# A change to a kernel

A Trainium2 kernel in raw Bass. Each change is traced through the code before it is run; then its result is given, and at the end why.

## The inputs

From the reference program:

~~~python
kernel_name = 'mk_gnn_resnorm_d1_gnn_r8_07de26'
~~~

The reference program's inputs, by name, type and shape:

~~~text
x: float32 [12500, 64]
src: int32 [400000]
dst: int32 [400000]
L0_gnn_w_lin: float32 [64, 64]
L0_gnn_b_lin: float32 [64]
L0_gnn_enc_in_w: float32 [64, 192]
L0_gnn_enc_in_b: float32 [192]
L0_gnn_enc_out_w: float32 [64, 64]
L0_gnn_enc_out_b: float32 [64]
L0_gnn_enc_ff_w: float32 [64, 64]
L0_gnn_enc_ff_b: float32 [64]
L0_gnn_pma_lin_w: float32 [64, 64]
L0_gnn_pma_lin_b: float32 [64]
L0_gnn_pma_seed: float32 [1, 64]
L0_gnn_pma_in_w: float32 [64, 192]
L0_gnn_pma_in_b: float32 [192]
L0_gnn_pma_out_w: float32 [64, 64]
L0_gnn_pma_out_b: float32 [64]
L0_gnn_pma_ff_w: float32 [64, 64]
L0_gnn_pma_ff_b: float32 [64]
L0_gnn_dec_in_w: float32 [64, 192]
L0_gnn_dec_in_b: float32 [192]
L0_gnn_dec_out_w: float32 [64, 64]
L0_gnn_dec_out_b: float32 [64]
L0_gnn_dec_ff_w: float32 [64, 64]
L0_gnn_dec_ff_b: float32 [64]
~~~

## The kernel

This version passes the check below. Parts that the changes do not touch are left out, as marked.

~~~python
from contextlib import ExitStack
import concourse.bass as bass
from concourse import mybir
ALU = mybir.AluOpType
ACT = mybir.ActivationFunctionType
F32 = mybir.dt.float32
I32 = mybir.dt.int32
BF16 = mybir.dt.bfloat16
U8 = mybir.dt.uint8
AX_X = mybir.AxisListType.X
P = 128
D = 64
DEG = 32
QUADS = P // DEG
OCT = 8
PAIRS = OCT // 2
OCTS_PER_IT = P // (QUADS * OCT)
RING = 8
MASKED = -3.0e38
FLT_MAX = 3.4028234663852886e38
EPS = 1e-5
SAMPLES = 1250
SAMPLE_TILES = 25
ROW = 3 * D
CHUNK = 4
STAGED = 16
DIRECT = 4
FILLED = 4
DIRECT_BUFFER = (0, 1, 2, 3)
PERIOD = 16
L_SCORES = 1
L_SOFTMAX = 2
L_NORM = 3
L_ATTEND = 4
L_H2 = 4
L_FF = 4
L_PMA = 4
L_BACK = 5
L_MASK2 = 8
L_SEED = 8
L_SEED_T = 9
L_WEIGHTS = 10
L_POOL = 11
L_DEC1 = 12
L_DEC2 = 13
L_OUT = 14
L_Y = 15
AT_SEARCH = -6
AT_STRETCH = -8
AT_SHIFT = -4
AT_ROWS = -15
AT_ACT_ROWS = -21
ACT_FIRST = 2 * PERIOD // 4
ACT_STEPS = range(-19, -6)
class Step:
    def __init__(self, group, at, octets):
        self.group, self.at, self.looped, self.octets = group, at, not isinstance(group, int), octets
    def octet(self, lag):
        n = self.group * PERIOD + (self.at - lag)
        return n if self.looped else min(n, self.octets)
    def batch(self, lag):
        return self.group * (PERIOD // 2) + (self.at - lag) // 2
    def iteration(self, lag):
        return self.group * (PERIOD // 4) + (self.at - lag) // 4
    def round(self, lag):
        return self.group * (PERIOD // RING) + (self.at - lag) // RING
    def period(self, lag):
        return self.group + (self.at - lag) // PERIOD
    def slot(self, lag, n):
        return (self.at - lag) % n
    def has(self, lag):
        return self.looped or 0 <= self.at - lag < self.octets
    def has_batch(self, lag):
        return (self.at - lag) % 2 == 0 and (self.looped or 0 <= self.at - lag < self.octets)
    def has_iteration(self, lag):
        return (self.at - lag) % 4 == 0 and (self.looped or 0 <= self.at - lag < self.octets)
def wait(eng, sem, count):
    if isinstance(count, int) and count <= 0:
        return
    eng.wait_ge(sem, count)
def wait_apart(eng, sem, count, passed):
    if isinstance(count, int) and count <= 0:
        return
    eng.wait_ge(sem, count)
    if not isinstance(count, int):
        eng.sem_inc(passed, 1)
def gnn_kernel(nc, a, out):
    x, src, dst = a["x"], a["src"], a["dst"]
    w = {k[len("L0_gnn_"):]: v for k, v in a.items() if k.startswith("L0_gnn_")}
    N, E = x.shape[0], src.shape[0]
    ITS = -(-N // P)
    NPAD = ITS * P
    LAST = N - (ITS - 1) * P
    FULL = ITS - 1
    CHUNKS = -(-ITS // CHUNK)
    FILLS = 2 * FILLED
    OCTETS = -(-N // (QUADS * OCT))
    STRIDE = E // SAMPLES
    WIN = STRIDE + DEG
    WIN_BYTES = 2 * WIN * 4
    assert x.shape[1] == D and SAMPLES * STRIDE == E and STRIDE % DEG == 0 and WIN < 512 and ITS % 2 == 0
    SAMPLE_ROWS = SAMPLES // SAMPLE_TILES
    assert (SAMPLES - 1) // 16 * 16 == SAMPLES - 2 and ITS - (CHUNKS - 1) * CHUNK == 2 and CHUNKS > STAGED
    assert STAGED * CHUNK * ROW == RING * OCT * ROW
    BITS = 9
    SHIFTS = 6
    FILL_AFTER = (24, 24, 24, 24, 24)
    ITEMS = [item for c in range(CHUNKS)
             for item in [("chunk", c)] + [("fill", f) for f, at in enumerate(FILL_AFTER) if at == c]]
    AHEAD = len(ITEMS)
    ITEMS += [("fill", f) for f in range(len(FILL_AFTER), FILLS)]
    def pairs_in(i):
        kind, n = ITEMS[i]
        return (min((n + 1) * CHUNK, ITS) - n * CHUNK) // 2 if kind == "chunk" else CHUNK // 2
    def place_of(i):
        kind, n = ITEMS[i]
        return n if kind == "fill" or n < STAGED else STAGED // 2 + (n - STAGED) % (STAGED // 2)
    def kept_from(i):
        kind, n = ITEMS[i]
        return n if kind == "fill" else n - STAGED // 2 if n >= STAGED else None
    def tiles_of(octet):
        if not isinstance(octet, int):
            return OCT
        return min(max(-(-N // QUADS) - octet * OCT, 0), OCT)
    LOOP_FROM = L_Y + 1
    GROUPS = (OCTETS - LOOP_FROM) // PERIOD - 1
    LOOP_TO = LOOP_FROM + PERIOD * GROUPS
    END = OCTETS + L_Y
    EARLY = (LOOP_TO - 1 - L_Y) // OCTS_PER_IT + 1
    NORM_PARTS = 7
    PARTS = [(EARLY * i // NORM_PARTS, EARLY * (i + 1) // NORM_PARTS) for i in range(NORM_PARTS)] + [(EARLY, ITS)]
    assert LOOP_TO + 1 + 2 * NORM_PARTS < END
    with ExitStack() as ctx:
        def sb(name, shape, dt=F32):
            return ctx.enter_context(nc.sbuf_tensor(name, shape, dt))
        def sem(name):
            return ctx.enter_context(nc.semaphore(name))
        win_table = nc.dram_tensor("win_table", (SAMPLES, 2 * WIN), I32).ap()
        win_bytes = win_table.rearrange("r n -> (r n)").unsqueeze(0).bitcast(U8)
        table = nc.dram_tensor("node_table", (N, ROW), F32).ap()
        gathered = sb("gathered", [P, RING, OCT * ROW])
# ... lines 142 to 156 left out
        count_turned = sb("count_turned", [P, DEG])
        count_slot = sb("count_slot", [P, ITS * DEG])
        rows = sb("rows", [P, ITS, D])
        count_seed = sb("count_seed", [P, ITS, QUADS])
        empty2 = sb("empty2", [P, P])
        scores2 = sb("scores2", [P, P])
# ... lines 163 to 173 left out
        decr = sb("decr", [D, P])
        stats = sb("stats", [P, ITS, 6])
        nonempty = sb("nonempty", [P, ITS])
        lnv = sb("lnv", [P, 5, ITS])
        ident = sb("ident", [P, P])
        fold = consts[:, 0:P]
# ... lines 180 to 182 left out
        iota_j = sb("iota_j", [P, DEG])
        node_f = sb("node_f", [P, ITS])
        eps = sb("eps", [P, 1])
        wtab = sb("wtab", [P, ROW])
# ... lines 187 to 196 left out
        wqT2, wkT2_, wvT2, wo2, wkT2, wide, wv23 = (
            borrowed[:, i * D:(i + 2) * D].rearrange("p (a b) -> p a b", a=2) for i in range(10, 24, 2))
        cols = sb("cols", [P, 24])
        COLS = ["b_lin", "ff_b", "pma_b", "seed", "bq2", "bk2", "bv2", "bo2", "bff2", "bv3", "bo3", "bff3",
                "qs", "b1", "b3", "c2", "bv1", "bo1", "bq1", "q_b"]
        col = {n: i for i, n in enumerate(COLS)}
        def c_(n, rows_=D):
            return cols[0:rows_, col[n]:col[n] + 1]
        samples = sb("samples", [P, SAMPLES])
        sample_f = lnv[0:SAMPLE_ROWS, 0, 0:SAMPLE_TILES]
        sample_diag = xp_rows[0:SAMPLE_ROWS, :, :].rearrange("p s n -> p (s n)")[
            :, 24 * D:24 * D + SAMPLES].rearrange("p (k r) -> p k r", k=SAMPLE_TILES)
        ones = pool_part[0:SAMPLE_ROWS, 0:P]
        flags = [sb(f"flags{i}", [P, n], BF16) for i, n in enumerate((SAMPLES, WIN, WIN))]
        odd_turned = sb("odd_turned", [P, 4, DEG], I32)
        win_row = sb("win_row", [P, 4])
        win_idx = sb("win_idx", [P, 4], I32)
        win_first = sb("win_first", [P, DIRECT])
        win_elem = sb("win_elem", [P, DIRECT], I32)
        windows = sb("windows", [P, 4, 2 * WIN + DEG], I32)
        sample_i = windows[0:SAMPLE_ROWS, 2, 0:SAMPLE_TILES]
        node_i = windows[:, 3, 0:ITS]
        iota_ji = windows[:, 3, ITS:ITS + DEG]
        below = sb("below", [P, 1])
        below_i = sb("below_i", [P, 1], I32)
        upto = sb("upto", [P, 1])
        below_bits = sb("below_bits", [P, BITS], I32)
        bit_of = sb("bit_of", [P, BITS], I32)
        count = sb("count", [P, 4, 1])
        count_quad = sb("count_quad", [P, 4, QUADS])
        staged = gathered[:, :, :].rearrange("p s n -> p (s n)").rearrange("p (c n) -> p c n", c=STAGED)
        turned = qT[:, 0:2, 0:2 * P]
        x_slots = hT[:, RING // 2:RING, :].rearrange("p s n -> p (s n)")
        ps = ctx.enter_context(nc.psum_tensor("ps", [P, 8, 512], F32))
        B_Q, B_HX, B_S, B_AV, B_FF, B_POOL, B_SEED = 0, 1, 2, 4, 5, 6, 7
        ps_scores = ps[:, B_S:B_S + 2, :].rearrange("p o n -> p (o n)").rearrange("p (o n) -> p o n", o=2)[:, :, 0:256]
        ps_slots = ps_scores.rearrange("p o (t j) -> p o t j", j=DEG)
        ps_iota = ps[:, B_S, 256:256 + DEG]
        ps_seed = ps[:, B_SEED, 0:P]
        ps_seedT = ps[:, B_POOL, P:2 * P]
        ps_fin = ps[:, B_POOL, 2 * P:3 * P]
        psf = ps[:, :, :].rearrange("p b n -> p (b n)")
        ps_samples = psf[:, 5 * 512:5 * 512 + SAMPLES]
        ps_counts = ps[:, B_S + 1, 256:256 + QUADS + 1]
        w_in = sem("w_in")
        w_first = sem("w_first")
        w_tab = sem("w_tab")
        w_tab_pe = sem("w_tab_pe")
        samples_in = sem("samples_in")
        samples_ps = sem("samples_ps")
        samples_sb = sem("samples_sb")
        table_in = sem("table_in")
        out_done = sem("out_done")
        pool_cst = sem("pool_cst")
        pool_zero = sem("pool_zero")
        dve_zero = sem("dve_zero")
        parts_zero = sem("parts_zero")
        dve_chain = sem("dve_chain")
        prep = sem("prep")
        prep_pe = sem("prep_pe")
        sampled = sem("sampled")
        pieces_ok = sem("pieces_ok")
        win_idx_ready = sem("win_idx_ready")
        win_first_ok = sem("win_first_ok")
        win_elem_ready = sem("win_elem_ready")
        x_turned = sem("x_turned")
        x_copied = sem("x_copied")
        tab_ps = sem("tab_ps")
        tab_even = sem("tab_even")
        tab_odd = sem("tab_odd")
        tab_out = [sem(f"tab_out{i}") for i in range(-(-CHUNKS // 4))]
        x_got = [sem(f"x_got{i}") for i in range(FILLS)]
        samples_read = sem("samples_read")
        x_in = [sem(f"x_in{i}") for i in range(6)]
        win_in = [sem(f"win_in{i}") for i in range(4)]
        odd_in = [[sem(f"odd_in{b}{q}") for q in range(QUADS)] for b in range(3)]
        act_in = [sem(f"act_in{q}") for q in range(QUADS)]
        act_idx_ok = sem("act_idx_ok")
        act_turned_ready = sem("act_turned_ready")
# ... lines 276 to 296 left out
        xp_sb = sem("xp_sb")
        back_ps = sem("back_ps")
        back_sb = sem("back_sb")
        seed_ps = sem("seed_ps")
        mask_ok = sem("mask_ok")
        s_sb = sem("s_sb")
        s_top = sem("s_top")
        s_diff = sem("s_diff")
        p_exp = sem("p_exp")
        p_sum = sem("p_sum")
        p_share = sem("p_share")
        p_norm = sem("p_norm")
        p_diag = sem("p_diag")
        m2_cmp = sem("m2_cmp")
        m2_ok = sem("m2_ok")
        s2_sb = sem("s2_sb")
        s2_top = sem("s2_top")
        s2_diff = sem("s2_diff")
        p2_exp = sem("p2_exp")
        p2_sum = sem("p2_sum")
        p2_share = sem("p2_share")
        p2_norm = sem("p2_norm")
        seedT_ps = sem("seedT_ps")
        weights2_ok = sem("weights2_ok")
        pool_ps = sem("pool_ps")
        pool_own = sem("pool_own")
        pooled_ok = sem("pooled_ok")
        fin_ps = sem("fin_ps")
        pooledT_ok = sem("pooledT_ok")
        hid1_ok = sem("hid1_ok")
        pvec_ok = sem("pvec_ok")
        hid2_ok = sem("hid2_ok")
        dec_ok = sem("dec_ok")
        decr_ok = sem("decr_ok")
        y_ok = sem("y_ok")
        stats_ok = sem("stats_ok")
        ln_ok = sem("ln_ok")
        ln_std = sem("ln_std")
        ln_inv = sem("ln_inv")
        ln_shifted = sem("ln_shifted")
        normed = sem("normed")
        pe_passed, pool_passed, dve_passed = sem("pe_passed"), sem("pool_passed"), sem("dve_passed")
        sp_passed, act_passed = sem("sp_passed"), sem("act_passed")
        block = ctx.enter_context(nc.Block())
        def gathers_of(s, lag, tiles):
            first = 1 if s.slot(lag, RING) < FILLED else 0
            return s.round(lag) * (16 * OCT) + (16 * tiles - 16 * OCT * first)
        def steps(eng, body):
            for t in range(LOOP_FROM):
                body(Step(0, t, OCTETS))
            with eng.Fori(0, GROUPS) as group:
                for k in range(PERIOD):
                    body(Step(group, LOOP_FROM + k, OCTETS))
            for t in range(LOOP_TO, END + 1):
                body(Step(0, t, OCTETS))
        WEIGHT_LOADS = []
        def vec(name, lo=0, hi=D):
            return w[name][lo:hi].rearrange("(n o) -> n o", o=1)
        def load(dst_ap, src_ap):
            WEIGHT_LOADS.append((dst_ap, src_ap))
        FIRST_LOADS = [(wlin[0:D, :], w["w_lin"]), (wraw, w["enc_in_w"]), (mats["enc_out"][:, :], w["enc_out_w"]),
                       (wlin[D:P, :], w["w_lin"])]
        load(p_in[:, :], w["pma_in_w"])
        load(d_in[:, :], w["dec_in_w"])
        load(mats["p_out"][:, :], w["pma_out_w"])
        load(mats["p_ff"][:, :], w["pma_ff_w"])
        load(mats["d_out"][:, :], w["dec_out_w"])
        load(mats["d_ff"][:, :], w["dec_ff_w"])
        load(c_("b_lin"), vec("b_lin"))
        load(cols[D:P, col["b_lin"]:col["b_lin"] + 1], vec("b_lin"))
        load(c_("bq1"), vec("enc_in_b"))
        load(c_("bv1"), vec("enc_in_b", 2 * D, 3 * D))
        load(c_("bo1"), vec("enc_out_b"))
        load(cols[D:P, col["bo1"]:col["bo1"] + 1], vec("enc_out_b"))
        load(c_("ff_b"), vec("enc_ff_b"))
        load(cols[D:P, col["ff_b"]:col["ff_b"] + 1], vec("enc_ff_b"))
        load(c_("pma_b"), vec("pma_lin_b"))
        load(cols[D:P, col["pma_b"]:col["pma_b"] + 1], vec("pma_lin_b"))
        load(c_("seed"), w["pma_seed"].rearrange("o n -> n o"))
# ... lines 376 to 383 left out
        DIAG_LOADS = [(ff_diag[0:D, 0:D], w["enc_ff_w"]), (ff_diag[D:P, D:P], w["enc_ff_w"]),
                      (pma_diag[0:D, 0:D], w["pma_lin_w"]), (pma_diag[D:P, D:P], w["pma_lin_w"])]
        ALL_WEIGHTS = 16 * (len(WEIGHT_LOADS) + len(DIAG_LOADS))
        POOL_CONSTS = 4
        X_PARTS = [(0, 12), (12, 32), (32, 52), (52, 76), (76, FULL)]
        def part_of(m):
            return sum(1 for lo, _ in X_PARTS if lo <= m) - 1 if m < FULL else len(X_PARTS)
        def by_partition(t):
            return t[0:FULL * P].rearrange("(p m) d -> p m d", m=FULL)
        @block.sync
        def _(sp):
            sp.dma_start(sample_i[:, :], dst.rearrange("(p k n) -> p k n", k=SAMPLE_TILES, n=STRIDE)[:, :, 0],
                         allow_slow_non_contiguous=True).then_inc(samples_in, 16)
            sp.wait_ge(dve_zero, 1)
            sp.dma_start(rows[0:LAST, FULL, :], x[N - LAST:N, :]).then_inc(x_in[len(X_PARTS)], 16)
            for i, (lo, hi) in enumerate(X_PARTS):
                sp.dma_start(rows[:, lo:hi, :], by_partition(x)[:, lo:hi, :]).then_inc(x_in[i], 16)
            sp.wait_ge(dve_zero, 2)
            later = WEIGHT_LOADS + DIAG_LOADS
            for i, (kind, c) in enumerate(ITEMS):
                if kind == "fill":
                    continue
                for d_, s_ in later[c:12 * len(later):12] if c < 12 else []:
                    sp.dma_start(d_, s_).then_inc(w_in, 16)
                sp.wait_ge(tab_even, i + 1)
                sp.wait_ge(tab_odd, i + 1)
                chunk = staged[:, place_of(i), :]
                if c < CHUNKS - 1:
                    sp.dma_start(by_partition(table)[:, c * CHUNK:(c + 1) * CHUNK, :],
                                 chunk.rearrange("p (m n) -> p m n", m=CHUNK)).then_inc(tab_out[c // 4], 16)
                else:
                    sp.dma_start(by_partition(table)[:, FULL - 1, :], chunk[:, 0:ROW]).then_inc(tab_out[c // 4], 16)
                    sp.dma_start(table[N - LAST:N, :], chunk[0:LAST, ROW:2 * ROW]).then_inc(tab_out[c // 4], 16)
# ... lines 417 to 424 left out
            def odd_rows(b, count):
                wait_apart(sp, odd_turned_ready, count, sp_passed)
                for q in range(QUADS):
                    _, at = nc.values_load_multi_w_load_instructions(
                        odd_turned[DEG * q:DEG * q + 1, b, :], engines=(mybir.EngineType.SP,), min_val=0,
                        max_val=(SAMPLES - 1) * WIN_BYTES,
                        skip_runtime_bounds_check_because="a count of the samples, less one, in bytes of a row")
                    for j in range(DEG):
                        sp.dma_start(windows[DEG * q + j:DEG * q + j + 1, 1 + b, 0:2 * WIN].bitcast(U8),
                                     win_bytes[:, bass.ds(at[j], WIN_BYTES)]).then_inc(odd_in[b][q], 16)
            sp.wait_ge(table_in, 64)
            with sp.Fori(0, (ITS - 6) // 4) as turn:
                for k in range(3):
                    odd_rows(k, turn * 3 + k + 1)
            odd_rows(0, (ITS - 6) // 4 * 3 + 1)
            stores = 0
            for part, (lo, end) in enumerate(PARTS):
                sp.wait_ge(normed, part + 1)
                hi = min(end, ITS - 1)
                sp.dma_start(by_partition(out)[:, lo:hi, :], rows[:, lo:hi, :]).then_inc(out_done, 16)
                stores += 1
                if end == ITS:
                    sp.dma_start(out[N - LAST:N, :], rows[0:LAST, ITS - 1, :]).then_inc(out_done, 16)
                    stores += 1
            sp.wait_ge(out_done, 16 * stores)
        @block.gpsimd
        def _(pool):
            nc.gpsimd.iota(node_i[:, 0:FULL], [[1, FULL]], 0, QUADS * FULL).then_inc(pool_cst, 1)
            nc.gpsimd.iota(node_i[:, FULL:ITS], [[1, 1]], FULL * P, QUADS).then_inc(pool_cst, 1)
            nc.gpsimd.iota(iota_ji[:, :], [[1, DEG]], 0, 0).then_inc(pool_cst, 1)
            nc.gpsimd.memset(ident[:, :], 0.0).then_inc(pool_zero, 1)
            pool.wait_ge(pool_zero, 1)
            def one_where_zero(view, pattern, base, mult=1):
                nc.gpsimd.affine_select(out=view, in_=view, compare_op=ALU.not_equal, fill=1.0, base=base,
                                        pattern=pattern, channel_multiplier=mult).then_inc(pool_cst, 1)
            one_where_zero(ident[:, :], [[-1, P]], 0)
            def gather_windows(s):
                wait_apart(pool, win_idx_ready, s.period(AT_STRETCH), pool_passed)
                at = s.slot(AT_STRETCH, PERIOD) // OCTS_PER_IT
                pool.indirect_dma_start(
                    out=windows[:, 0, 0:2 * WIN], out_offset=None, in_=win_table,
                    in_offset=bass.IndirectOffsetOnAxis(ap=win_idx[:, at:at + 1], axis=0)).then_inc(win_in[0], 16)
            def gather_direct(u):
                pool.wait_ge(win_elem_ready, u + 1)
                for c, edges in enumerate((dst, src)):
                    pool.indirect_dma_start(
                        out=windows[:, DIRECT_BUFFER[u], c * WIN:(c + 1) * WIN], out_offset=None,
                        in_=edges.rearrange("(n o) -> n o", o=1),
                        in_offset=bass.IndirectOffsetOnAxis(ap=win_elem[:, u:u + 1], axis=0)).then_inc(win_in[DIRECT_BUFFER[u]], 16)
# ... lines 474 to 478 left out
            for t in range(FILLED * OCT):
                pool.indirect_dma_start(
                    out=x_slots[:, t * D:(t + 1) * D], out_offset=None, in_=x,
                    in_offset=bass.IndirectOffsetOnAxis(ap=idx[:, 0, t:t + 1], axis=0)).then_inc(x_got[t // CHUNK], 16)
            for i in range(len(tab_out)):
                stored = 2 if i == len(tab_out) - 1 else 4
                pool.wait_ge(tab_out[i], 16 * stored)
            def step(s):
# ... lines 487 to 498 left out
                if not s.looped and s.at < FILLED:
                    return
                first = s.slot(0, PERIOD) * OCT
                for t in range(tiles_of(s.octet(0))):
                    pool.indirect_dma_start(
                        out=gathered[:, s.slot(0, RING), t * ROW:(t + 1) * ROW], out_offset=None, in_=table,
                        in_offset=bass.IndirectOffsetOnAxis(
                            ap=idx[:, first // DEG, first % DEG + t:first % DEG + t + 1], axis=0),
                    ).then_inc(g_in[s.slot(0, RING)], 16)
            steps(pool, step)
        @block.tensor
        def _(pe):
            flat = sample_diag[:, :, :].rearrange("p k r -> p (k r)")
            def spread(lo, hi):
                pe.matmul(ps_samples[:, lo:hi], ones, flat[:, lo:hi], start=True, stop=True).then_inc(samples_ps, 1)
            def both(t):
                return t.rearrange("p a b -> p (a b)")
# ... lines 516 to 531 left out
            def turn_x(i):
                kind, n = ITEMS[i]
                wait(pe, x_copied, i - 1)
                if kind == "fill":
                    pe.wait_ge(x_got[n], 16 * CHUNK)
                    for k in range(CHUNK // 2):
                        lo = (CHUNK * n + 2 * k) * D
                        mm = pe.transpose(ps[:, i % 2, k * P:(k + 1) * P], x_slots[:, lo:lo + 2 * D], ident[:, :])
                else:
                    last = min((n + 1) * CHUNK, ITS)
                    for part in sorted({part_of(m) for m in range(n * CHUNK, last)}):
                        pe.wait_ge(x_in[part], 16)
                    for k in range((last - n * CHUNK) // 2):
                        m = n * CHUNK + 2 * k
# ... lines 546 to 592 left out
            def turn(s, c, bank):
                for p in range(PAIRS):
                    lo = 2 * p * ROW + c
                    mm = pe.transpose(ps[:, bank, p * P:(p + 1) * P],
                                      gathered[:, s.slot(0, RING), lo:lo + 2 * ROW - 2:3], ident[:, :])
                return mm
# ... lines 599 to 701 left out
            def fin_op(s, lag, ready, out_, lhs, rhs):
                wait_apart(pe, ready, s.iteration(lag) + 1, pe_passed)
                if rhs is ident:
                    mm = pe.transpose(out_, lhs[:, :], rhs[0:lhs.shape[0], 0:lhs.shape[0]])
                else:
                    mm = pe.matmul(out_, lhs[:, :], rhs[:, :], start=True, stop=True)
                mm.then_inc(fin_ps, 1)
            steps(pe, step)
        @block.scalar
        def _(act):
            def copy(o, i):
                return nc.scalar.activation(o, i, ACT.Copy)
            for d_, s_ in FIRST_LOADS:
                act.dma_start(d_, s_).then_inc(w_first, 16)
            def turned_x(i):
                width = P * pairs_in(i)
                act.wait_ge(x_turned, i + 1)
                wait(act, tab_ps, i - 1)
                copy(turned[:, i % 2, 0:width], ps[:, i % 2, 0:width]).then_inc(x_copied, 1)
            def rows_even(lo, hi):
                turned_x(lo)
                for i in range(lo, hi):
                    if i + 1 < hi:
                        turned_x(i + 1)
                    act.wait_ge(tab_ps, i + 1)
                    if kept_from(i) is not None:
                        act.wait_ge(tab_out[kept_from(i) // 4], 16 * 4)
                    copy(staged[:, place_of(i), :].rearrange("p (k h n) -> p k h n", k=2, h=2)[:, 0:pairs_in(i), 0, :],
                         ps[:, 4 + i % 2, 0:pairs_in(i) * ROW].rearrange("p (k n) -> p k n", k=pairs_in(i))
                         ).then_inc(tab_even, 1)
            rows_even(0, AHEAD)
            rows_even(AHEAD, len(ITEMS))
            PLACES = [(r, i) for r in ACT_STEPS for i in range(3)]
            QUAD_PLACES = [9, 10, 10, 10]
            JOBS = [(q, DEG * i // n, DEG * (i + 1) // n) for q, n in enumerate(QUAD_PLACES) for i in range(n)]
# ... lines 737 to 800 left out
            def deviation(lo, hi, n):
                act.wait_ge(ln_ok, 5 * n)
                nc.scalar.activation(lnv[:, 3, lo:hi], lnv[:, 2, lo:hi], ACT.Sqrt, bias=eps[:, 0:1], scale=1.0
                                     ).then_inc(ln_std, 1)
            steps(act, step)
            deviation(EARLY, ITS, 2)
        @block.vector
        def _(dve):
            V = nc.vector
            chained = [0]
            def link(ins):
                chained[0] += 1
                ins.then_inc(dve_chain, 1)
                dve.wait_ge(dve_chain, chained[0])
            V.memset(rows[:, FULL, :], 0.0).then_inc(dve_zero, 1)
            V.memset(ff_diag[:, :], 0.0)
            V.memset(pma_diag[:, :], 0.0).then_inc(dve_zero, 1)
# ... lines 818 to 821 left out
            for lo, hi in ((0, 12), (12, SAMPLE_TILES)):
                V.tensor_tensor(sample_diag[:, lo:hi, :],
                                ident[0:SAMPLE_ROWS, 0:SAMPLE_ROWS].unsqueeze(1).broadcast_to(
                                    (SAMPLE_ROWS, hi - lo, SAMPLE_ROWS)),
                                sample_f[:, lo:hi].unsqueeze(2).broadcast_to((SAMPLE_ROWS, hi - lo, SAMPLE_ROWS)),
                                ALU.mult).then_inc(samples_sb, 1)
            V.memset(consts[:, :], 0.0)
            V.memset(windows[:, :, 2 * WIN:2 * WIN + DEG], 0)
# ... lines 830 to 842 left out
            PIECES = [(0, 512), (512, 1024), (1024, SAMPLES)]
            def count_piece(i):
                lo, hi = PIECES[i]
                lo = max(lo, 1)
                dve.wait_ge(samples_ps, i + 1)
                V.tensor_scalar(flags[0][:, lo:hi], ps_samples[:, lo:hi], node_f[:, 0:1], None, ALU.is_lt, ALU.add,
                                accum_out=win_row[:, i:i + 1]).then_inc(pieces_ok, 1)
            def element_of_row(u):
                dve.wait_ge(win_first_ok, u + 1)
                V.tensor_scalar(win_elem[:, u:u + 1], win_first[:, u:u + 1], float(STRIDE), float(E - WIN), ALU.mult, ALU.min
                                ).then_inc(win_elem_ready, 1)
            def weights_done(ins, n):
                ins.then_inc(w_tab, 1)
                dve.wait_ge(w_tab, n)
# ... lines 857 to 874 left out
            last = V.tensor_copy(samples[:, :], ps_samples)
            last.then_inc(samples_read, 1)
            dve.wait_ge(samples_read, 1)
            link(V.memset(samples[:, 0:1], -1.0))
# ... lines 879 to 888 left out
            def count_rows(u, h, count):
                V.tensor_scalar(flags[0][:, :], samples[:, :], node_f[:, bass.ds(u, 1)], None, ALU.is_lt, ALU.add,
                                accum_out=win_row[:, h:h + 1]).then_inc(sampled, 1)
                dve.wait_ge(sampled, count)
            def rows_of(s):
# ... lines 894 to 899 left out
                else:
# ... lines 901 to 903 left out
                    wait_apart(dve, odd_idx_ok, n, dve_passed)
                    V.transpose(odd_turned[:, at - 1, :], win_idx[:, at:at + 1].broadcast_to((P, DEG))
                                ).then_inc(odd_turned_ready, 1)
            def act_rows_of(s):
                u = s.iteration(AT_ACT_ROWS)
                n = s.period(AT_ACT_ROWS) - 1
                count_rows(u, 0, u - 1)
                V.tensor_scalar(win_idx[:, 0:1], win_row[:, 0:1], -1.0, float(WIN_BYTES), ALU.add, ALU.mult
                                ).then_inc(act_idx_ok, 1)
                wait_apart(dve, act_idx_ok, n, dve_passed)
                V.transpose(odd_turned[:, 3, :], win_idx[:, 0:1].broadcast_to((P, DEG))).then_inc(act_turned_ready, 1)
            def elements_of(u):
                count_rows(u, u % 2, u)
                V.tensor_scalar(win_first[:, u:u + 1], win_row[:, u % 2:u % 2 + 1], -1.0, None, ALU.add
                                ).then_inc(win_first_ok, 1)
                element_of_row(u)
            def direct_landed(u):
                b = DIRECT_BUFFER[u]
                dve.wait_ge(win_in[b], 32 * DIRECT_BUFFER[0:u + 1].count(b))
            def landed(s):
# ... lines 924 to 931 left out
                elif not s.looped and u < ACT_FIRST:
                    dve.wait_ge(win_in[0], 32 + 16)
                else:
                    for q in range(QUADS):
                        dve.wait_ge(act_in[q], s.period(AT_SEARCH) * (16 * DEG) - 16 * DEG)
                return at
            def count_edges(u, h, buffer):
                dst_win = windows[:, buffer, 0:WIN]
                node = node_f[:, bass.ds(u, 1)]
                V.tensor_scalar(flags[1][:, :], dst_win, node, None, ALU.is_lt, ALU.add, accum_out=below[:, :]
                                ).then_inc(found, 1)
                V.tensor_scalar(flags[2][:, :], dst_win, node, None, ALU.is_le, ALU.add, accum_out=upto[:, :]
                                ).then_inc(found, 1)
                dve.wait_ge(found, u * 2 + 2)
                V.tensor_copy(below_i[:, :], below[:, :]).then_inc(found_int, 1)
                V.tensor_scalar(count[:, h, :], upto[:, :], below[:, :], float(DEG), ALU.subtract, ALU.min
                                ).then_inc(found_int, 1)
                dve.wait_ge(found_int, u * 2 + 2)
                V.tensor_tensor(below_bits[:, :], below_i[:, :].broadcast_to((P, BITS)), bit_of[:, :], ALU.bitwise_and
                                ).then_inc(bits_ok, 1)
                V.tensor_scalar(count_quad[:, h, :], quad_of[:, :], count[:, h, :], None, ALU.mult).then_inc(count_ok, 1)
                V.transpose(count_turned[:, :], count[:, h, :].broadcast_to((P, DEG))).then_inc(bits_ok, 1)
                wait_apart(dve, bits_ok, u * 2 + 2, dve_passed)
                V.tensor_copy(count_slot[:, bass.ds(u * DEG, DEG)], count_turned[:, :])
            def shift(u, buffer, bits):
                src_win = windows[:, buffer, WIN:2 * WIN + DEG]
                for b in bits:
                    far = min((1 << b) - 1, WIN - (1 << b)) + DEG
                    V.copy_predicated(src_win[:, 0:far], below_bits[:, b:b + 1].broadcast_to((P, far)),
                                      src_win[:, 1 << b:(1 << b) + far]).then_inc(shifted, 1)
                    wait_apart(dve, shifted, u * BITS + (BITS - b), dve_passed)
            def index_of(buffer, at):
                src_win = windows[:, buffer, WIN:2 * WIN + DEG]
                V.transpose(idx[:, at, :], src_win[:, 0:DEG]).then_inc(idx_ready, 1)
            def search(u):
                direct_landed(u)
                count_edges(u, u, u)
                shift(u, u, range(BITS - 1, -1, -1))
                index_of(u, u)
            def table_odd(i):
                dve.wait_ge(tab_ps, i + 1)
                if kept_from(i) is not None:
                    dve.wait_ge(tab_out[kept_from(i) // 4], 16 * 4)
                V.tensor_copy(staged[:, place_of(i), :].rearrange("p (k h n) -> p k h n", k=2, h=2)[:, 0:pairs_in(i), 1, :],
                              ps[:, 2 + i % 2, 0:pairs_in(i) * ROW].rearrange("p (k n) -> p k n", k=pairs_in(i))
                              ).then_inc(tab_odd, 1)
# ... lines 978 to 995 left out
            def mark(ins):
                marked[0] += 1
                ins.then_inc(prep, 1)
                dve.wait_ge(prep, marked[0])
# ... lines 1000 to 1007 left out
            V.tensor_tensor(c_("bv1"), ps[0:D, 4, 2:3], c_("bv1"), ALU.add)
            link(V.tensor_scalar(c_("qs"), ps[0:D, 4, 0:1], c_("bq2"), D ** -0.5, ALU.add, ALU.mult))
            mark(V.tensor_copy(wide.rearrange("p a b -> p (a b)"), c_("qs").broadcast_to((D, P))))
            dve.wait_ge(prep_pe, 14)
            V.tensor_tensor(c_("bo1", P), c_("b_lin", P), c_("bo1", P), ALU.add).then_inc(dve_chain, 1)
            chained[0] += 1
            V.tensor_scalar(c_("q_b", P), ps[:, 6, D:D + 1], D ** -0.5, None, ALU.mult)
            V.tensor_copy(seed_u[0:D, 6:7], ps[0:D, 6, 3 * D + 1:3 * D + 2])
            V.tensor_copy(seed_u[D:P, 7:8], ps[D:P, 6, 3 * D + 1:3 * D + 2])
# ... lines 1017 to 1030 left out
            def by_slot(ap):
                return ap.rearrange("p (t j) -> p t j", j=DEG)
            iota_slots = iota_j[:, :].unsqueeze(1).broadcast_to((P, 2, DEG))
            searched = [0]
            def step(s):
                if s.has_iteration(L_Y):
                    y_rows(s)
                if s.has_batch(L_SOFTMAX):
                    n = s.batch(L_SOFTMAX)
                    dve.wait_ge(s_ps, n + 1)
                    V.tensor_tensor(
                        empty[:, :].rearrange("p (o t j) -> p o t j", o=2, j=DEG),
                        ps_iota.unsqueeze(1).unsqueeze(1).broadcast_to((P, 2, OCT, DEG)),
                        count_slot[:, bass.ds(n * 16, 16)].rearrange("p (o t) -> p o t", o=2).unsqueeze(3).broadcast_to(
                            (P, 2, OCT, DEG)), ALU.is_ge).then_inc(mask_ok, 1)
                    if s.has_iteration(L_SOFTMAX):
                        m = s.iteration(L_SOFTMAX)
                        V.tensor_copy(count_seed[:, bass.ds(m, 1), :].rearrange("p m a -> p (m a)"), ps_counts[:, 0:QUADS])
                        V.tensor_scalar(nonempty[:, bass.ds(m, 1)], ps_counts[:, QUADS:QUADS + 1], 0.0, None, ALU.is_gt
                                        ).then_inc(counts_read, 1)
                    dve.wait_ge(mask_ok, n + 1)
                    V.scalar_tensor_tensor(ps_scores, empty[:, :].rearrange("p (h n) -> p h n", h=2), MASKED, ps_scores,
                                           ALU.mult, ALU.add).then_inc(s_sb, 1)
                if s.has_batch(L_NORM):
                    pr = probs[:, s.slot(L_NORM, 4) // 2, :]
# ... lines 1056 to 1059 left out
                if s.has_batch(L_NORM):
                    dve.wait_ge(p_sum, n + 1)
                    V.reciprocal(share[:, :], total[:, :]).then_inc(p_share, 1)
                if s.has_batch(L_NORM):
                    dve.wait_ge(p_share, n + 1)
                    V.tensor_tensor(pr.rearrange("p (h t j) -> p h t j", h=2, j=DEG), ps_slots,
                                    share[:, :].rearrange("p (h t) -> p h t", h=2).unsqueeze(3).broadcast_to(
                                        (P, 2, OCT, DEG)), ALU.mult).then_inc(p_norm, 1)
                if s.has(L_H2):
                    wait(dve, av_ps, s.octet(L_H2 - 1))
                    wait(dve, ff_ps, s.octet(L_H2 + 1))
                    V.scalar_tensor_tensor(h2[:, s.slot(L_H2, 2), :], ps[:, B_AV, :], c_("bo1", P),
                                           hT[:, s.slot(L_H2, RING), :], ALU.add, ALU.add).then_inc(h2_sb, 1)
                if s.has_batch(L_SOFTMAX):
                    n = s.batch(L_SOFTMAX)
                    dve.wait_ge(s_sb, n + 1)
                    V.tensor_reduce(top[:, :].rearrange("p (h t) -> p h t", h=2), ps_slots, AX_X, ALU.max
                                    ).then_inc(s_top, 1)
                if s.has_batch(L_SOFTMAX):
                    dve.wait_ge(s_top, n + 1)
                    V.tensor_tensor(ps_slots, ps_slots,
                                    top[:, :].rearrange("p (h t) -> p h t", h=2).unsqueeze(3).broadcast_to(
                                        (P, 2, OCT, DEG)), ALU.subtract).then_inc(s_diff, 1)
                if s.has_batch(L_NORM):
                    dve.wait_ge(p_norm, n + 1)
                    wait(dve, av_ps, s.octet(L_NORM + 2))
                    to_diagonal(s, pr, 0, QUADS // 2)
                if s.has_iteration(L_WEIGHTS):
                    wait(dve, seedT_ps, s.iteration(L_WEIGHTS) + 1)
                    wait(dve, pool_ps, s.iteration(L_WEIGHTS))
                    V.tensor_tensor(
                        weights2[:, :, :, :],
                        ps_seedT.rearrange("p (c t) -> p c t", c=OCTS_PER_IT)[:, :, 0:OCT].unsqueeze(3).broadcast_to(
                            (P, OCTS_PER_IT, OCT, QUADS)),
                        quad_of[:, :].unsqueeze(1).unsqueeze(1).broadcast_to((P, OCTS_PER_IT, OCT, QUADS)),
                        ALU.mult).then_inc(weights2_ok, 1)
                if s.has_iteration(L_DEC2):
                    m = s.iteration(L_DEC2)
                    wait(dve, fin_ps, m * 6 + 3)
                    V.scalar_tensor_tensor(pvec[:, :], ps_fin[0:D, :], c_("bff2"), hid1[:, :], ALU.add, ALU.max
                                           ).then_inc(pvec_ok, 1)
                if s.has_iteration(L_OUT):
                    out_rows(s)
                part = -1 if s.looped else s.at - (LOOP_TO + 1)
                if part == 0:
                    moments(0, EARLY, 0)
                part = part // 2 - 1 if part % 2 == 0 and part // 2 <= NORM_PARTS else -1
                if part >= 0:
                    norm_shift(part)
                if s.has(L_FF):
                    wait(dve, ff_ps, s.octet(L_FF - 1))
                    wait(dve, pma_ps, s.octet(L_FF + 1))
                    V.scalar_tensor_tensor(xb[:, s.slot(L_FF, 2), :], ps[:, B_FF, :], c_("ff_b", P),
                                           h2[:, s.slot(L_FF, 2), :], ALU.add, ALU.max).then_inc(xb_sb, 1)
                if part >= 0:
                    norm_scale(part)
                if s.has_batch(L_NORM):
                    to_diagonal(s, pr, QUADS // 2, QUADS)
                if s.has_iteration(L_Y):
                    y_stats(s)
                if s.has_iteration(L_MASK2):
                    m = s.iteration(L_MASK2)
                    wait(dve, s2_sb, m)
                    dve.wait_ge(counts_read, m + 1)
                    V.tensor_tensor(empty2[:, :].rearrange("p (a j) -> p a j", j=DEG),
                                    iota_j[:, :].unsqueeze(1).broadcast_to((P, QUADS, DEG)),
                                    count_seed[:, bass.ds(m, 1), :].rearrange("p m a -> p (m a)").unsqueeze(2)
                                    .broadcast_to((P, QUADS, DEG)), ALU.is_ge).then_inc(m2_cmp, 1)
                    dve.wait_ge(m2_cmp, m + 1)
                    V.tensor_scalar(empty2[:, :], empty2[:, :], MASKED, None, ALU.mult).then_inc(m2_ok, 1)
                if s.has_iteration(L_SEED):
                    m = s.iteration(L_SEED)
                    dve.wait_ge(m2_ok, m + 1)
                    dve.wait_ge(seed_ps, s.octet(L_SEED - 4))
                    wait(dve, seedT_ps, m)
                    V.scalar_tensor_tensor(scores2[:, :], ps_seed, c_("c2", P), empty2[:, :], ALU.add, ALU.add
                                           ).then_inc(s2_sb, 1)
                if s.has_iteration(L_SEED):
                    m = s.iteration(L_SEED)
                    dve.wait_ge(s2_sb, m + 1)
                    V.tensor_reduce(top2[:, :], by_slot(scores2[:, :]), AX_X, ALU.max).then_inc(s2_top, 1)
                    dve.wait_ge(s2_top, m + 1)
                    V.tensor_tensor(by_slot(scores2[:, :]), by_slot(scores2[:, :]),
                                    top2[:, :].unsqueeze(2).broadcast_to((P, QUADS, DEG)), ALU.subtract
                                    ).then_inc(s2_diff, 1)
                if s.has_iteration(L_SEED_T):
                    m = s.iteration(L_SEED_T)
                    dve.wait_ge(p2_exp, m + 1)
                    V.tensor_reduce(total2[:, :], by_slot(scores2[:, :]), AX_X, ALU.add).then_inc(p2_sum, 1)
                    dve.wait_ge(p2_sum, m + 1)
                    V.reciprocal(share2[:, :], total2[:, :]).then_inc(p2_share, 1)
                    dve.wait_ge(p2_share, m + 1)
                    V.tensor_tensor(by_slot(scores2[:, :]), by_slot(scores2[:, :]),
                                    share2[:, :].unsqueeze(2).broadcast_to((P, QUADS, DEG)), ALU.mult
                                    ).then_inc(p2_norm, 1)
                if s.has_iteration(L_POOL):
                    m = s.iteration(L_POOL)
                    dve.wait_ge(pool_ps, m + 1)
                    V.tensor_tensor(pool_part[:, :].rearrange("p (t d) -> p t d", d=D),
                                    ps[:, B_POOL, :].rearrange("p (t d) -> p t d", d=D),
                                    tile_of[:, :].unsqueeze(2).broadcast_to((P, OCT, D)), ALU.mult
                                    ).then_inc(pool_own, 1)
                    dve.wait_ge(pool_own, m + 1)
                    wait(dve, fin_ps, m * 6 - 5 if s.looped or m > 0 else 0)
                    V.tensor_reduce(pooled[:, :], pool_part[:, :].rearrange("p (t d) -> p d t", d=D), AX_X, ALU.add
                                    ).then_inc(pooled_ok, 1)
# ... lines 1166 to 1179 left out
                if s.has_iteration(AT_ACT_ROWS) and s.slot(AT_ACT_ROWS, PERIOD) == 0 and (
                        s.looped or s.at >= 4 * ACT_FIRST + AT_ACT_ROWS):
                    act_rows_of(s)
            def to_diagonal(s, pr, first, last):
                for q in range(first, last):
                    lo = DEG * q
                    V.transpose(probs_diag[lo:lo + DEG, s.slot(L_NORM, 4) // 2, :, lo:lo + DEG],
                                pr[lo:lo + DEG, :].rearrange("p (t j) -> p t j", j=DEG)).then_inc(p_diag, 1)
            def out_rows(s):
                m = s.iteration(L_OUT)
                if s.has_iteration(L_WEIGHTS):
                    dve.wait_ge(seedT_ps, s.iteration(L_WEIGHTS) + 1)
                dve.wait_ge(fin_ps, m * 6 + 5)
                V.scalar_tensor_tensor(dec[:, :], ps_fin[0:D, :], c_("bff3"), hid2[:, :], ALU.add, ALU.max
                                       ).then_inc(dec_ok, 1)
                dve.wait_ge(dec_ok, m + 1)
                V.tensor_scalar(decr[:, :], dec[:, :], 0.0, FLT_MAX, ALU.max, ALU.min).then_inc(decr_ok, 1)
            def y_rows(s):
                if s.at == L_Y:
                    for i in range(len(x_in)):
                        dve.wait_ge(x_in[i], 16)
                m = s.iteration(L_Y)
                dve.wait_ge(fin_ps, m * 6 + 6)
                row = rows[:, bass.ds(m, 1), :].rearrange("p m d -> p (m d)")
                V.scalar_tensor_tensor(row, ps_fin[:, 0:D], nonempty[:, bass.ds(m, 1)], row, ALU.mult, ALU.add
                                       ).then_inc(y_ok, 1)
            def y_stats(s):
                m = s.iteration(L_Y)
                row = rows[:, bass.ds(m, 1), :].rearrange("p m d -> p (m d)")
                dve.wait_ge(y_ok, m + 1)
                V.bn_stats(stats[:, bass.ds(m, 1), :].rearrange("p m n -> p (m n)"), row).then_inc(stats_ok, 1)
            def moments(lo, hi, before):
                dve.wait_ge(stats_ok, hi)
                mean, half, var = (lnv[:, i, lo:hi] for i in range(3))
                done = 5 * before
                V.tensor_tensor(mean, stats[:, lo:hi, 1], stats[:, lo:hi, 4], ALU.add).then_inc(ln_ok, 1)
                V.tensor_tensor(half, stats[:, lo:hi, 1], stats[:, lo:hi, 4], ALU.subtract).then_inc(ln_ok, 1)
                V.tensor_tensor(var, stats[:, lo:hi, 2], stats[:, lo:hi, 5], ALU.add).then_inc(ln_ok, 1)
                dve.wait_ge(ln_ok, done + 3)
                V.scalar_tensor_tensor(half, half, D / 4.0, half, ALU.mult, ALU.mult).then_inc(ln_ok, 1)
                V.tensor_scalar(mean, mean, 0.5, None, ALU.mult)
                dve.wait_ge(ln_ok, done + 4)
                link(V.tensor_tensor(var, var, half, ALU.add))
                V.tensor_scalar(var, var, 1.0 / D, None, ALU.mult).then_inc(ln_ok, 1)
            def by_row(part, i):
                lo, hi = PARTS[part]
                return lnv[:, i, lo:hi].unsqueeze(2).broadcast_to((P, hi - lo, D))
            def norm_shift(part):
                lo, hi = PARTS[part]
                if lo in (0, EARLY):
                    first, last = (0, EARLY) if lo == 0 else (EARLY, ITS)
                    dve.wait_ge(ln_std, 1 if lo == 0 else 2)
                    V.reciprocal(lnv[:, 4, first:last], lnv[:, 3, first:last]).then_inc(ln_inv, 1)
                V.tensor_tensor(rows[:, lo:hi, :], rows[:, lo:hi, :], by_row(part, 0), ALU.subtract
                                ).then_inc(ln_shifted, 1)
            def norm_scale(part):
                lo, hi = PARTS[part]
                dve.wait_ge(ln_inv, 1 if lo < EARLY else 2)
                dve.wait_ge(ln_shifted, part + 1)
                V.tensor_tensor(rows[:, lo:hi, :], rows[:, lo:hi, :], by_row(part, 4), ALU.mult).then_inc(normed, 1)
            steps(dve, step)
            moments(EARLY, ITS, 1)
            norm_shift(NORM_PARTS)
            norm_scale(NORM_PARTS)
_OUT = (12500, 64)
def kernel(**inputs):
    import numpy as np
    import concourse.bacc as bacc
    from concourse.bass_utils import run_bass_kernel_spmd
    nc = bacc.Bacc("TRN2", target_bir_lowering=False, num_devices=1)
    arrays, args = {}, {}
    for name, value in inputs.items():
        arr = np.ascontiguousarray(value)
        arrays[f"in_{name}"] = arr
        args[name] = nc.dram_tensor(f"in_{name}", arr.shape, mybir.dt.from_np(arr.dtype), kind="ExternalInput").ap()
    out = nc.dram_tensor("out_rows", _OUT, F32, kind="ExternalOutput").ap()
    gnn_kernel(nc, args, out)
    r = run_bass_kernel_spmd(nc, [arrays], core_ids=[0])
    return r.results[0]["out_rows"]
~~~

## The check

Each version is built for the chip and then run in the instruction-level simulator with its race detector on. The run must end, and the outputs must be finite and agree with the reference within bounds. A version can fail by a data race, a semaphore race, a deadlock, NaN or inf, wrong values, a read of memory that it has not written, or a refusal by the build. The simulator fills memory that was never written with NaN and refuses most reads of bytes that still belong to an earlier tile.

## Change 1, to the kernel above

~~~diff
--- before.py
+++ after.py
@@ -233,6 +233,8 @@
         ps_slots = ps_scores.rearrange("p o (t j) -> p o t j", j=DEG)
         ps_iota = ps[:, B_S, 256:256 + DEG]
         ps_seed = ps[:, B_SEED, 0:P]
+        ps_mean = ps[:, B_S, 256 + DEG:256 + DEG + ITS]
+        ps_inv = ps[:, B_S + 1, 256 + DEG:256 + DEG + ITS]
         ps_seedT = ps[:, B_POOL, P:2 * P]
         ps_fin = ps[:, B_POOL, 2 * P:3 * P]
         psf = ps[:, :, :].rearrange("p b n -> p (b n)")
@@ -1217,26 +1219,26 @@
                 V.tensor_tensor(var, stats[:, lo:hi, 2], stats[:, lo:hi, 5], ALU.add).then_inc(ln_ok, 1)
                 dve.wait_ge(ln_ok, done + 3)
                 V.scalar_tensor_tensor(half, half, D / 4.0, half, ALU.mult, ALU.mult).then_inc(ln_ok, 1)
-                V.tensor_scalar(mean, mean, 0.5, None, ALU.mult)
+                V.tensor_scalar(ps_mean[:, lo:hi], mean, 0.5, None, ALU.mult)
                 dve.wait_ge(ln_ok, done + 4)
                 link(V.tensor_tensor(var, var, half, ALU.add))
                 V.tensor_scalar(var, var, 1.0 / D, None, ALU.mult).then_inc(ln_ok, 1)
-            def by_row(part, i):
+            def by_row(part, values):
                 lo, hi = PARTS[part]
-                return lnv[:, i, lo:hi].unsqueeze(2).broadcast_to((P, hi - lo, D))
+                return values[:, lo:hi].unsqueeze(2).broadcast_to((P, hi - lo, D))
             def norm_shift(part):
                 lo, hi = PARTS[part]
                 if lo in (0, EARLY):
                     first, last = (0, EARLY) if lo == 0 else (EARLY, ITS)
                     dve.wait_ge(ln_std, 1 if lo == 0 else 2)
-                    V.reciprocal(lnv[:, 4, first:last], lnv[:, 3, first:last]).then_inc(ln_inv, 1)
-                V.tensor_tensor(rows[:, lo:hi, :], rows[:, lo:hi, :], by_row(part, 0), ALU.subtract
+                    V.reciprocal(ps_inv[:, first:last], lnv[:, 3, first:last]).then_inc(ln_inv, 1)
+                V.tensor_tensor(rows[:, lo:hi, :], rows[:, lo:hi, :], by_row(part, ps_mean), ALU.subtract
                                 ).then_inc(ln_shifted, 1)
             def norm_scale(part):
                 lo, hi = PARTS[part]
                 dve.wait_ge(ln_inv, 1 if lo < EARLY else 2)
                 dve.wait_ge(ln_shifted, part + 1)
-                V.tensor_tensor(rows[:, lo:hi, :], rows[:, lo:hi, :], by_row(part, 4), ALU.mult).then_inc(normed, 1)
+                V.tensor_tensor(rows[:, lo:hi, :], rows[:, lo:hi, :], by_row(part, ps_inv), ALU.mult).then_inc(normed, 1)
             steps(dve, step)
             moments(EARLY, ITS, 1)
             norm_shift(NORM_PARTS)
~~~

### Trace

1. The diff, hunk by hunk.
 - Views: `ps_mean` is bank `B_S` = 2, columns 288 to 288+ITS. `ps_inv` is bank `B_S + 1` = 3, same columns.
 - `moments`: the halved mean is written to `ps_mean[:, lo:hi]` instead of back to `lnv[:, 0]`.
 - `by_row`: takes a tensor instead of an index into `lnv`.
 - `norm_shift`: the reciprocal writes `ps_inv` instead of `lnv[:, 4]`, and the subtract reads `ps_mean`.
 - `norm_scale`: the multiply reads `ps_inv`. No semaphore, count or wait changes.

2. Sizes. N = 12500 gives ITS = 98, LAST = 84, FULL = 97. The new columns are 288 to 386, inside the bank's 512. In bank 2, `ps_scores` holds 0 to 256 and `ps_iota` 256 to 288. In bank 3, `ps_scores` holds 0 to 256 and `ps_counts` 256 to 261. No printed view used in the steps shares bytes with the new columns. `ps_samples` starts at bank 5.

3. Operand legality. The scalar and reciprocal ops write fp32 to PSUM from the Vector engine, a 4-byte dtype. Each `tensor_tensor` has `rows` in SBUF plus one PSUM input, and one PSUM tensor input is what the engine may take. The broadcast with step 0 in the last dimension has the same shape as before. Nothing here gives the build a reason to refuse.

4. Do the bytes survive PE matmuls with `start=True` in banks 2 and 3? The Trainium skill's PSUM page says that the first matmul of a group clears the written-bits of the bank, not the data. The Vector values in columns 288 to 386 therefore stay, as those of `ps_iota` must. Values are not lost this way.

5. Producers before readers. `ps_mean[:, 0:EARLY]` is written before the linked `var` add, which is waited on through `dve_chain`, and before the fifth `ln_ok`. ACT's `deviation` waits `ln_ok, 5 * n`, and `norm_shift` waits `ln_std`. `ps_inv` carries `ln_inv`, and `norm_scale` waits for it. In `moments`, the only reader of the halved mean is `norm_shift`; `half` and `var` come from `stats`. No unwritten read appears, and later parts 1 to 6 reuse the first part's reciprocal over 0 to EARLY.

6. Schedule with real numbers. OCTETS = ceil(12500/32) = 391. LOOP_FROM = 16. GROUPS = (391 - 16)//16 - 1 = 22. LOOP_TO = 16 + 352 = 368. END = 406. EARLY = (368 - 1 - 15)//4 + 1 = 89. `moments(0, EARLY, 0)` runs at step 369. `norm_shift(part)` and `norm_scale(part)` for parts 0 to 6 run at steps 371, 373, ..., 383. The octets continue to 390, so scores are still being made at all of these steps.

7. Which engines use banks 2 and 3 at step 371? `has_batch(L_NORM)` is true: (371 - 3)/2 = 184. The vector stream waits `p_sum, 185`, makes the reciprocal, waits `p_share, 185`, then reads `ps_slots` and increments `p_norm` to 185. After that, batch 184's scores are no longer needed in PSUM. The next batch, 185 (octets 370 and 371), must be written to the same `ps_scores` by TensorE before the vector stream passes `dve.wait_ge(s_ps, n + 1)` with n = 185 at step 372.

8. Does anything place `norm_shift(0)` on one side of those matmuls? The question is whether the bank-2 read is ordered with the bank-2 score write. After `p_norm` at step 371 the vector stream does the `h2` op, half of `to_diagonal`, any iteration work, then `norm_shift(0)`, whose only printed wait is `ln_std`. The `h2` waits are `av_ps` 368 and `ff_ps` 368 - 1 or nearby, counts about octets near 367. The first wait on batch 185's scores, `s_ps` 186, comes only at step 372, after both normalization ops. So no vector wait puts the score writes first.

9. The other direction: would TensorE hold its score matmuls until the vector read ends? Among the semaphores that could say so are `ln_shifted` and `normed`. Those have printed waits in the vector and sync streams, and the diff adds no TensorE wait. The score part of the tensor `step` is left out. In the unchanged program `norm_shift` touched only SBUF, so the score matmuls had no cause to wait for it. `p_norm` is incremented before `norm_shift(0)` is even issued.

10. Correction to step 8: the exact `ff_ps` count is `s.octet(L_H2 + 1)` = 371 - 5 = 366, and the `av_ps` count is 371 - 3 = 368. Neither concerns the scores of octets 370 or 371, so the conclusion holds.

11. Does sharing a bank matter when the columns differ? The PSUM page of the Trainium skill says that TensorE writing and VectorE reading one bank and quadrant at once raises a collision even at disjoint columns, and that reads can then return wrong data. All 128 partitions are read here. `norm_shift(0)` covers rows 0 to 12, 768 elements per partition, so the window is long. The kernel shows the same concern in `out_rows`, which waits for `seedT_ps` before reading `ps_fin`, a different column range of bank 6.

12. Other places. At step 369 `moments` writes `ps_mean` in bank 2 just after `p_norm` for batch 183, against the scores of batch 184: the same exposure. `norm_scale` reads bank 3 against the odd octet of the batch or `ps_counts`. It waits for `ff_ps` through the FF op, but not for the scores. ACT's exponentials of `ps_scores` follow `s_diff`, which comes at even steps, so they are less exposed. The final `moments(EARLY, ITS, 1)` comes after the last step, when `fin_ps` has been awaited and scores are over.

13. Deadlock and counts: increments of `ln_ok`, `ln_inv`, `ln_shifted` and `normed` are the same in number and order, so no wait becomes unsatisfiable.

14. Weighing: bytes, legality, values and counts all hold. The fault is the unordered sharing of banks 2 and 3 between the vector normalization at steps 369 to 383 and the TensorE score matmuls released by `p_norm`. It exists whatever the timing and should be reported as a PSUM bank conflict, first at `moments` or `norm_shift(0)`. The remaining doubt is the left-out tensor step.

Verdict before the run: it fails with a data race (chance of passing: 7 in 100).

### Result

The version failed with a data race.

~~~text
PsumBankConflict: PSUM bank conflict (core 0): PE WRITE(ps) and the earlier DVE READ(ps) both use PSUM bank 3, partitions 0-31, and nothing orders them: the earlier instruction is DVE instruction #6511 and engine PE is only synchronized with DVE instructions through #6510.
Prior Instruction I-11123 : DVE TensorTensor wait:S[ln_shifted]>=1 out=[dt.float32@rows_set:[[6272, 128], [1, 768]]] in=[dt.float32@rows_set:[[6272, 128], [1, 768]], dt.float32@ps_set+1824:[[4096, 128], [1, 12], [0, 64]]] op=AluOpType.mult  update:S[normed]++1
Current Instruction I-5799 :  PE Matmult out=[dt.float32@ps_set+1536:[[4096, 32], [1, 64]]] in=[dt.float32@h_apart_set+1024:[[2048, 128], [1, 64]], dt.float32@qT_set+1536:[[2048, 128], [1, 32]]] start_tensor_calc=True stop_tensor_calc=True tile_size=(128, 32) tile_position=(0, 0) 
~~~

## Trying a fix

Step 12 found it: `norm_scale(0)`, DVE #6511, reads `ps_inv` at 1824, bank 3 column 288, while octet 371's PE matmul writes column 0 of bank 3. PE is synchronized only through #6510, likely the FF op. Bank 2 serves: the next octet there is 372, behind `p_norm`.

~~~diff
--- before.py
+++ after.py
@@ -235,5 +235,5 @@
         ps_seed = ps[:, B_SEED, 0:P]
         ps_mean = ps[:, B_S, 256 + DEG:256 + DEG + ITS]
-        ps_inv = ps[:, B_S + 1, 256 + DEG:256 + DEG + ITS]
+        ps_inv = ps[:, B_S, 256 + DEG + ITS:256 + DEG + 2 * ITS]
         ps_seedT = ps[:, B_POOL, P:2 * P]
         ps_fin = ps[:, B_POOL, 2 * P:3 * P]
~~~

At odd steps the `av_ps` wait before `h2` likely puts the even octet's bank 2 scores before the normalization, and the next `p_norm` holds back the following ones. Both vectors then use bank 2; columns 386 to 484 fit in 512 and meet no printed view used in the steps. Counts stay as they are. The left-out order of scores and attention on TensorE is the main risk. Chance of passing: 85 in 100.

The patched version failed with a data race.

~~~text
PsumBankConflict: PSUM bank conflict (core 0): PE WRITE(ps) and the earlier DVE READ(ps) both use PSUM bank 2, partitions 0-31, and nothing orders them: the earlier instruction is DVE instruction #6511 and engine PE is only synchronized with DVE instructions through #6510. Two engines may not access one 2048-byte PSUM bank within the same 32-partition quadrant at the same time, reads included and whether or not their bytes overlap (here partitions 0-127 on DVE and 0-31 on PE): the bank is one single-ported RAM per partition and the hardware does not arbitrate. On trn2 the NEFF runs to completion and NRT reports TRAINIUM_NC_ERROR_TYPE_PSUM_COLLISION (NRT_EXEC_COMPLETED_WITH_ERR, code 1004), a colliding read can return corrupted data and a colliding Activation or DVE write is mostly dropped; measured for every pairing of a PE write, an Activation read or write and a DVE read or write in one block, clean across quadrants and across banks. Order the two with a semaphore wait, or put them on different banks. (neuron-cc's scheduler fences such pairs, in a pass concourse does not run; Tile 
~~~

### A second try, on top of the first

The first patch fell short: it moved `ps_inv` to bank 2, yet the premise that the even octet's scores precede `norm_scale` did not hold. The visible part of the message (its instruction lines are cut) still names DVE #6511, now in bank 2, against a PE write synchronized through #6510. The vector order at step 371 is `norm_shift(0)`, the FF op, `norm_scale(0)`. So #6510 is likely the FF op, whose `xb_sb` PE awaits, and the PE write likely belongs to the next scores, after that wait. The shift, read ahead of the FF op in the same bank, was not reported. The repair can put `norm_scale` ahead of an increment that PE already awaits before those writes. Beside `norm_shift`, before the FF op, `xb_sb` covers both for all seven parts. `moments` already stands there; the last part follows all steps.

~~~diff
--- before.py
+++ after.py
@@ -1109,4 +1109,5 @@
                 if part >= 0:
                     norm_shift(part)
+                    norm_scale(part)
                 if s.has(L_FF):
                     wait(dve, ff_ps, s.octet(L_FF - 1))
@@ -1114,6 +1115,4 @@
                     V.scalar_tensor_tensor(xb[:, s.slot(L_FF, 2), :], ps[:, B_FF, :], c_("ff_b", P),
                                            h2[:, s.slot(L_FF, 2), :], ALU.add, ALU.max).then_inc(xb_sb, 1)
-                if part >= 0:
-                    norm_scale(part)
                 if s.has_batch(L_NORM):
                     to_diagonal(s, pr, QUADS // 2, QUADS)
~~~

The multiply becomes an instruction ahead of the FF op, so the `xb_sb` wait that likely orders PE after #6510 now covers it. Its waits on `ln_inv` and `ln_shifted` name increments issued just before it on the same engine, so no deadlock arises and every count stays. The remaining risk is a left-out PE write to bank 2 that comes before the FF wait in a later step, or one that the first report hid. Chance of passing: 80 in 100.

The patched version passed the check.

The run confirms that a `norm_scale` placed before the FF op is ordered with TensorE in bank 2; the patched version was not run on a chip. It cures the fault and gives up having the FF op between the two normalization ops. The move was not tested with `ps_inv` in bank 3. Both tries guessed at left-out TensorE lines. "increments issued just before it" is false for `ln_inv` in parts 1 to 6: of parts 0 to 6 only part 0 issues it.

## Why change 1 failed

The deciding rule is in the PSUM page of the Trainium skill and in the message: order is needed per bank and quadrant, not per column. Before the change the multiply read `lnv[:, 4]` in SBUF, so its `normed` increment, awaited only in the printed sync stream, was enough. By that page, overlap on a chip raises `PSUM_COLLISION` and a colliding read mostly returns wrong data, so a chip is exposed to harm (not run).

The trace in hindsight. Steps 11 and 12 decided it: disjoint columns of one bank still conflict, and step 12 names the reported read, `norm_scale` in bank 3.

Step 8's "`ff_ps` 368 - 1 or nearby" is inexact for the `h2` wait: the count is 371 - 5 = 366, as step 10 says.

Step 14's "first at `moments` or `norm_shift(0)`" is false: the first reported read is `norm_scale(0)`. The second run reported DVE #6511 again after `ps_inv` had moved to bank 2, so the place of the multiply in the vector stream mattered, not bank 3 alone. The patched version keeps `moments` and `norm_shift` in bank 2 where they stood and passes, so the exposure that steps 8, 9 and 12 feared for them was not borne out. Those steps rest on the left-out tensor `step`, as does "released by `p_norm`".

To carry over. When values read by the Vector engine move from SBUF into spare columns of a PSUM bank that TensorE still writes, find, for each new access, the waits that order it with the matmuls before and after it in the same bank and quadrants. An increment issued before the new read, even by the instruction just in front of it, does not cover it.
